# A change to a kernel

A Trainium2 kernel in raw Bass. Each change is traced through the code before it is run; then its result is given, and at the end why.

## The inputs

From the reference program:

~~~python
kernel_name = 'mk_cond_resid_d4_seqx_r8_8c8696'
~~~

The reference program's inputs, by name, type and shape:

~~~text
x: float32 [8, 256, 128]
cond_8: float32 [8, 8]
L0_cond_weight: float32 [8, 128, 128]
L0_cond_mask: float32 [128, 128]
L0_cond_bias: float32 [128]
L1_cond_W_base: float32 [128, 128]
L1_cond_b_base: float32 [128]
L1_cond_As: float32 [8, 16, 128]
L1_cond_Bs: float32 [8, 128, 16]
L2_cond_skill_gate: float32 [8, 128, 512]
L2_cond_skill_up: float32 [8, 128, 512]
L2_cond_skill_down: float32 [8, 512, 128]
L2_cond_shared_gate: float32 [128, 512]
L2_cond_shared_up: float32 [128, 512]
L2_cond_shared_down: float32 [512, 128]
L3_cond_W_up: float32 [8, 256, 128]
L3_cond_b_up: float32 [8, 256]
L3_cond_W_gate: float32 [8, 256, 128]
L3_cond_b_gate: float32 [8, 256]
L3_cond_W_down: float32 [8, 128, 256]
L3_cond_b_down: float32 [8, 128]
~~~

## The kernel

This version passes the check below. Parts that the changes do not touch are left out, as marked.

~~~python
from contextlib import ExitStack
import numpy as np
import concourse.bass as bass
from concourse import mybir
F32 = mybir.dt.float32
F32R = mybir.dt.float32r
I32 = mybir.dt.int32
ALU = mybir.AluOpType
ACT = mybir.ActivationFunctionType
AX_X = mybir.AxisListType.X
P = 128
B, S, D = 8, 256, 128
E = 8
RANK = 16
LORA_SCALE = 32.0 / RANK
I_MOE = 512
H_L3 = 256
TOKENS = B * S
PAIR = 2 * S
PAIRS = B // 2
SLAB = 3 * 256
SLAB_GU = 512
WIDE = 2 * SLAB_GU + 256
RAW_AT = SLAB_GU
DOWN_AT = 2 * SLAB_GU
HALVES = I_MOE // 256
SLABS_EXPERTS = E * HALVES
SLABS_L3 = E
MOE_LAYER_SCALE = 1.0 / 12
TBLK = D // RANK
UNITS_SHARED = PAIRS * 4
UNITS_ROUTED = B * 4
PREPS = UNITS_ROUTED + B
R0 = UNITS_SHARED
T0 = UNITS_SHARED + UNITS_ROUTED
W_SLOTS = 4
H_SLOTS = 4
DOWN_LAG = 3
ACC_AT = 2
ACC_BIAS = 2
WARM_UP = 4
HI_UNIT = {2: 0, 3: 1, 5: 2, 6: 3, 8: 4, 9: 5, 10: 6, 11: 7}
X2_AFTER_UNIT = {0: 1, 3: 2, 5: 3}
HI_L3_Q = {2 * e + 2: e for e in range(E)}
LO_L3_Q = {4 * k + 5: k for k in range(E // 2)}
BIAS_POOL_Q = 1
BIAS_DVE_Q = 8
POOL_SUMS = (0, 1, 2, 4)
FINISHED = (3, 5, 6, 7)
DMA = 16
C_COND = 0
C_ROW = C_COND + B * E
C_DIAG = C_ROW + B
C_RANK = C_DIAG + B * RANK
C_VECS = C_RANK + E
C_W = C_VECS + 2 + 5 * E
C_COLS = C_W + 4 * P
def build(nc, x_first, first_in, second_in, third_in, x_rest, slabs_moe, slabs_l3, slabs_shared, outT):
    with ExitStack() as ctx:
        def sb(name, shape, dt=F32):
            return ctx.enter_context(nc.sbuf_tensor(name, shape, dt))
        def bank(name):
            return ctx.enter_context(nc.psum_tensor(name, [P, 512], F32))
        def sem(name):
            return ctx.enter_context(nc.semaphore(name))
# ... lines 66 to 68 left out
        taken = [0]
        def early(*shape):
            n = int(np.prod(shape))
            at = taken[0]
            taken[0] += n
            part = scratch[:, at:at + n]
            return part if len(shape) == 1 else part.rearrange("p (a b) -> p a b", b=shape[1])
        x_res = sb("x_res", [P, TOKENS])
        cond_all = sb("cond_all", [P, C_COLS])
        second_sb = early(6, P)
        third_sb = early(4, P)
        zeros = early(S)
        cond_sb = cond_all[:, C_COND:C_ROW].rearrange("p (b e) -> p b e", e=E)
        cond_row = cond_all[:, C_ROW:C_DIAG]
        y_diag = cond_all[:, C_DIAG:C_RANK]
        rank_e = cond_all[:, C_RANK:C_VECS]
        lora_bT, mask = second_sb[:, 4, :], second_sb[:, 5, :]
        lora_a, w_baseT, ident, lora_aT = (third_sb[:, k, :] for k in range(4))
        w_l0_parts = [cond_all[:, C_W:C_COLS].rearrange("p (k o) -> p k o", o=P), second_sb[:, 0:4, :]]
        bias_l0, bias_l1 = cond_all[:, C_VECS:C_VECS + 1], cond_all[:, C_VECS + 1:C_VECS + 2]
        bias_l3 = cond_all[:, C_VECS + 2:C_W].rearrange("p (k e) -> p k e", e=E)
        cond_scaled = sb("cond_scaled", [P, B])
        lora_bw = early(B, P)
        base_i = early(P)
        a_bias_y = sb("a_bias_y", [P, B])
        w0_b = early(B, P)
        r1_b = early(B, P)
        m_b = early(B, P)
        c_b = sb("c_b", [P, B])
# ... lines 98 to 122 left out
        dn_hi = sb("dn_hi", [P, W_SLOTS, 256], F32R)
        dn_lo = sb("dn_lo", [P, W_SLOTS, 256], F32R)
        h_act = sb("h_act", [P, 2, 512])
        h_hi = sb("h_hi", [P, H_SLOTS, 512], F32R)
        h_lo = sb("h_lo", [P, H_SLOTS, 512], F32R)
        out_part = sb("out_part", [P, 2, S])
        table_first = sb("table_first", [P, 2])
        gate_ps = [bank("gate0"), bank("gate1")]
        up_ps = [bank("up0"), bank("up1"), bank("up2"), bank("up3")]
        acc_ps = ctx.enter_context(nc.psum_tensor("acc", [P, 2 * 512], F32))
        l3_up = [up_ps[0], up_ps[1], up_ps[3]]
        last_gate = [gate_ps[1][:, 0:S], gate_ps[0][:, 0:S]]
        last_up = [up_ps[1][:, 0:S], acc_ps[:, 512 + S:1024]]
        m_banks = [gate_ps[0][:, 0:S], gate_ps[1][:, 0:S], up_ps[1][:, 0:S], acc_ps[:, S:2 * S]]
        d_first, d_second, d_third, d_x, d_x_rest = (
            sem(n) for n in ("d_first", "d_second", "d_third", "d_x", "d_x_rest"))
        d_expert = [sem(f"d_expert{e}") for e in range(E)]
        d_l3 = [sem(f"d_l3_{k}") for k in range(E // 2)]
        d_gu = [sem(f"d_gu{k}") for k in range(W_SLOTS)]
        moe_hi, moe_lo = sem("moe_hi"), sem("moe_lo")
        l3_hi, l3_lo = sem("l3_hi"), sem("l3_lo")
        d_shared = [sem("d_shared0"), sem("d_shared1")]
        d_out = sem("d_out")
        dve_step, zeros_ready = sem("dve_step"), sem("zeros_ready")
        scaled_ready, bias_prod_ready = sem("scaled_ready"), sem("bias_prod_ready")
        bw_ready, base_ready = sem("bw_ready"), sem("base_ready")
# ... lines 149 to 153 left out
        w0_sum, lora_sum = sem("w0_sum"), sem("lora_sum")
        w0_ready, r1_ready = sem("w0_ready"), sem("r1_ready")
        m_sum, m_ready = sem("m_sum"), sem("m_ready")
        a_bias_sum, a_bias_ready, c_sum = sem("a_bias_sum"), sem("a_bias_ready"), sem("c_sum")
        x2_first_sum, x2_sum, x2_ready, x2_hi_half, x2_hi, x2_lo = (
            sem(n) for n in ("x2_first_sum", "x2_sum", "x2_ready", "x2_hi_half", "x2_hi", "x2_lo"))
        shift_ready, exp_ready, table_ready = sem("shift_ready"), sem("exp_ready"), sem("table_ready")
# ... lines 161 to 164 left out
        down_done = sem("down_done")
        acc_read = sem("acc_read")
        wd_hi_done, wd_lo_done = sem("wd_hi_done"), sem("wd_lo_done")
        biased, summed, finished = sem("biased"), sem("summed"), sem("finished")
        x3_hi, x3_lo = sem("x3_hi"), sem("x3_lo")
        block = ctx.enter_context(nc.Block())
        def acc(group, n):
            return acc_ps[:, bass.ds((group % 2) * 512, n)]
        def l3_acc(t):
            return (acc(0, S), acc(1, S), up_ps[2][:, 0:S], acc(0, S), up_ps[3][:, 0:S], gate_ps[1][:, 0:S],
                    gate_ps[0][:, 0:S], up_ps[0][:, 0:S])[t]
        def slab_of(engine, q):
            return engine.value_load(slab_at[0:1, bass.ds(q, 1)], min_val=0,
                                     max_val=(SLABS_EXPERTS + SLABS_L3 - 1) * WIDE)
        def slab_cols(at, offset, n):
            return slabs_flat[:, bass.ds(at + offset, n)]
        def hi_part(first, n):
            return slabs[:, first:first + n, 0:SLAB_GU]
        def raw_part(first, n):
            return slabs[:, first:first + n, RAW_AT:RAW_AT + SLAB_GU]
        def x2_ps(b):
            if b < 2:
                return up_ps[2 + b][:, 0:S]
            return acc_ps[:, 512 + (b % 2) * S:512 + (b % 2 + 1) * S]
        def h_of(u):
            return up_ps[u % 4][:] if u < T0 else l3_up[(u - T0) % 3][:]
        def rows(ap, b):
            return ap.unsqueeze(1).to_broadcast([P, b, ap.shape[-1]])
        slabs_flat = slabs[:].rearrange("p s w -> p (s w)")
        @block.sync
        def _(sp):
            sp.dma_start(cond_all[:, :], first_in).then_inc(d_first, DMA)
            sp.dma_start(second_sb[:, :, :], second_in).then_inc(d_second, DMA)
            sp.dma_start(third_sb[:, :, :], third_in).then_inc(d_third, DMA)
            sp.dma_start(x_res[:, 0:PAIR], x_first).then_inc(d_x, DMA)
            sp.dma_start(sh_raw[:, 0:SLAB], slabs_shared[0]).then_inc(d_shared[0], DMA)
            sp.dma_start(sh_raw[:, SLAB:], slabs_shared[1]).then_inc(d_shared[1], DMA)
            sp.dma_start(x_res[:, PAIR:], x_rest).then_inc(d_x_rest, DMA)
            for e in range(E):
                sp.dma_start(slabs[:, 2 * e:2 * e + 2, RAW_AT:], slabs_moe[:, 2 * e:2 * e + 2, :]).then_inc(d_expert[e], DMA)
            for k in range(E // 2):
                if k == 1:
                    sp.wait_ge(x2_sum, PAIRS - 1)
                first = SLABS_EXPERTS + 2 * k
                sp.dma_start(slabs[:, first:first + 2, RAW_AT:], slabs_l3[:, 2 * k:2 * k + 2, :]).then_inc(d_l3[k], DMA)
            sp.wait_ge(table_ready, 1)
            sp.wait_ge(moe_lo, E)
            for q in range(PREPS):
                if q == UNITS_ROUTED:
# ... lines 214 to 219 left out
            for t in (0, 1, 2, 3, 5, 6, 7):
                if t in POOL_SUMS:
                    sp.wait_ge(summed, POOL_SUMS.index(t) + 1)
                else:
                    sp.wait_ge(finished, FINISHED.index(t) + 1)
                at = slice(t * S, (t + 1) * S)
                sp.dma_start(outT[:, at], x_res[:, at]).then_inc(d_out, DMA)
            sp.wait_ge(d_out, B * DMA)
        @block.tensor
        def _(pe):
            def mm(out, lhsT, rhs, start, stop):
                return nc.tensor.matmul(out, lhsT, rhs, start=start, stop=stop)
            def split_product(out, a_hi, a_lo, b_hi, b_lo, start=True, stop=True):
                mm(out, a_hi, b_hi, start, False)
                mm(out, a_hi, b_lo, False, False)
                return mm(out, a_lo, b_hi, False, stop)
            pe.wait_ge(zeros_ready, 1)
            for _ in range(WARM_UP):
                mm(acc_ps[:, 0:S], zeros[:, 0:P], zeros[:], True, True)
            for k in range(2):
                pe.wait_ge((d_first, d_second)[k], DMA)
                for i in range(4):
                    last = mm(up_ps[2 + k][:, i * P:(i + 1) * P], w_l0_parts[k][:, i, :], y_diag, True, True)
                last.then_inc(w0_sum, 1)
            pe.wait_ge(d_third, DMA)
            def lora(out, first_b, n):
                mm(out, lora_a, lora_bw[:, first_b:first_b + n, :].rearrange("p b o -> p (b o)"),
                   True, True).then_inc(lora_sum, 1)
            pe.wait_ge(bw_ready, 1)
            lora(gate_ps[0][:, 0:S], 0, 2)
            mm(acc_ps[:, 512:512 + B], lora_aT, bias_l0.to_broadcast([P, B]), True, True).then_inc(a_bias_sum, 1)
            pe.wait_ge(bw_ready, 2)
            lora(gate_ps[1][:], 2, 4)
            def matrix(p):
                pe.wait_ge(r1_ready, (1, 3, 3, 3)[p])
                pe.wait_ge(w0_ready, 2)
                if p == 3:
                    pe.wait_ge(acc_read, ACC_BIAS)
                for b in (2 * p, 2 * p + 1):
                    at = (b % 2) * P
                    last = mm(m_banks[p][:, at:at + P], w0_b[:, b, :], r1_b[:, b, :], True, True)
                last.then_inc(m_sum, 1)
            matrix(0)
            pe.wait_ge(bw_ready, 3)
            lora(up_ps[1][:, 0:S], 6, 2)
            pe.wait_ge(base_ready, 1)
            pe.wait_ge(a_bias_ready, 1)
            mm(acc_ps[:, 0:B], base_i[:], bias_l0.to_broadcast([P, B]), True, False)
            mm(acc_ps[:, 0:B], lora_bT, a_bias_y[:], False, True).then_inc(c_sum, 1)
            pe.wait_ge(d_x, DMA)
            def first_x2():
                pe.wait_ge(m_ready, 1)
                for b in range(2):
                    mm(x2_ps(b), m_b[:, b, :], x_res[:, b * S:(b + 1) * S], True, True).then_inc(x2_first_sum, 1)
            def x2(p):
                pe.wait_ge(m_ready, p + 1)
                pe.wait_ge(d_x_rest, DMA)
                if p == 1:
                    pe.wait_ge(a_bias_ready, 1)
                else:
                    pe.wait_ge(x2_ready, p)
                    pe.wait_ge(x2_lo, p)
                for k in range(2):
                    b = 2 * p + k
                    last = mm(x2_ps(b), m_b[:, b, :],
                              x_res[:, b * S:(b + 1) * S], True, True)
                last.then_inc(x2_sum, 1)
            def gate_free(u):
                if u >= 2:
                    pe.wait_ge(act_done, u - 1 if u <= T0 + 1 else T0 + 2 * (u - 1 - T0))
            def up_free(u):
                if u in (2, 3):
                    pe.wait_ge(x2_ready, 1)
                    pe.wait_ge(x2_lo, 1)
                elif u >= T0:
                    pe.wait_ge(h_lo_done, (T0 - 3, T0 - 2, T0)[u - T0] if u < T0 + 3 else u - 2)
                elif u >= 4:
                    pe.wait_ge(h_lo_done, u - 3)
            def up_bank(u):
                return up_ps[u % 4] if u < T0 else l3_up[(u - T0) % 3]
            def shared_up(p, c):
                u = 4 * p + c
                gate_free(u)
                up_free(u)
                at = (c // 2) * SLAB + (c % 2) * P
                tok = bass.ds(p * PAIR, PAIR)
                for out, off, done in ((gate_ps[c % 2], 0, gate_ready), (up_ps[c], 256, up_ready)):
                    w = slice(at + off, at + off + P)
                    split_product(out[:], sh_hi[:, w], sh_lo[:, w], x_hi[:, tok], x_lo[:, tok]).then_inc(done, 1)
            def first_shared_up():
# ... lines 310 to 318 left out
                for out, w, done in parts:
                    mm(out[:], sh_hi[:, w], x_lo[:, 0:PAIR], False, True).then_inc(done, 1)
            def hidden_split(u):
                pe.wait_ge(h_hi_done, u + 1)
                pe.wait_ge(h_lo_done, u + 1)
            def acc_bank_free(group):
                pe.wait_ge(acc_read, group + 1)
            def shared_down(p, c):
                u = 4 * p + c
                hidden_split(u)
                if c == 0:
                    acc_bank_free(p)
                if u == 0:
                    pe.wait_ge(m_ready, PAIRS)
                if u == 4:
                    pe.wait_ge(x2_ready, PAIRS)
                    pe.wait_ge(x2_lo, PAIRS)
                at = (c // 2) * SLAB + SLAB_GU + (c % 2) * P
                w = slice(at, at + P)
                split_product(acc(p, 512), sh_hi[:, w], sh_lo[:, w], h_hi[:, c, :], h_lo[:, c, :],
                              c == 0, c == 3).then_inc(down_done, 1)
            def weights_here(q):
                pe.wait_ge(d_gu[q % W_SLOTS], (q // W_SLOTS + 1) * DMA)
            def gate_up_split(q, off):
                slot = q % W_SLOTS
                return (w_gu[:, slot, off:off + P], w_gu[:, slot, SLAB_GU + off:SLAB_GU + off + P])
# ... lines 345 to 354 left out
            def slab_down(u, q, out, start, stop):
                hidden_split(u)
                pe.wait_ge(wd_hi_done, q + 1)
                pe.wait_ge(wd_lo_done, q + 1)
                for c in range(2):
                    w = slice(c * P, (c + 1) * P)
                    h = slice(c * S, (c + 1) * S)
                    last = split_product(out, dn_hi[:, q % W_SLOTS, w], dn_lo[:, q % W_SLOTS, w],
                                         h_hi[:, u % H_SLOTS, h], h_lo[:, u % H_SLOTS, h],
                                         start and c == 0, stop and c == 1)
                last.then_inc(down_done, 1)
            def routed_down(q):
                b, j = q // 4, q % 4
                if j == 0:
                    acc_bank_free(PAIRS + b)
                slab_down(R0 + q, q, acc(b, S), j == 0, j == 3)
            first_x2()
            matrix(1)
            matrix(2)
# ... lines 374 to 377 left out
            for u in range(1, UNITS_SHARED):
                p, c = u // 4, u % 4
                if p == 0:
                    pe.wait_ge(sh_hi_ready, c // 2 + 1)
                    pe.wait_ge(sh_lo_ready, c // 2 + 1)
                    pe.wait_ge(m_ready, 3)
                if c == 0:
                    pe.wait_ge(x2_hi, p + 1)
                    pe.wait_ge(x2_lo, p + 1)
# ... lines 387 to 450 left out
        def _(act):
# ... lines 452 to 455 left out
            for group in ((0, 1), (2, 3, 4, 5), (6, 7)):
                for b in group:
                    last = nc.scalar.activation(lora_bw[:, b], lora_bT, ACT.Identity, scale=cond_scaled[:, b:b + 1])
                last.then_inc(bw_ready, 1)
            def round_shared(k):
                act.wait_ge(d_shared[k], DMA)
                at = slice(k * SLAB, (k + 1) * SLAB)
                nc.scalar.activation(sh_hi[:, at], sh_raw[:, at], ACT.Copy).then_inc(sh_hi_ready, 1)
            def round_x2(p):
                act.wait_ge(x2_sum, p)
                for b in (2 * p, 2 * p + 1):
                    last = nc.scalar.activation(x_hi[:, b * S:(b + 1) * S], x2_ps(b), ACT.Identity, bias=c_b[:, b:b + 1])
                last.then_inc(x2_hi, 1)
            round_shared(0)
            act.wait_ge(top2_ready, 1)
            act.wait_ge(zeros_ready, 2)
            nc.scalar.activation(exp_pick[:], shift_pick[:], ACT.Exp).then_inc(second_ready, 1)
            nc.scalar.activation(table_first[:, 0:1], cond_sb[:, 0, 0:1], ACT.Gelu_apprx_tanh)
            act.wait_ge(x2_first_sum, 1)
            act.wait_ge(acc_read, ACC_BIAS)
            nc.scalar.activation(x_hi[:, 0:S], x2_ps(0), ACT.Identity, bias=c_b[:, 0:1]).then_inc(x2_hi_half, 1)
            round_shared(1)
            def gelu(u):
                act.wait_ge(gate_ready, u + 1)
                if u >= 2:
                    act.wait_ge(prod_done, u - 1)
                nc.scalar.activation(h_act[:, u % 2, :], gate_ps[u % 2][:], ACT.Gelu_apprx_tanh).then_inc(act_done, 1)
            def round_h(u):
                act.wait_ge(prod_done, u + 1)
                if u >= H_SLOTS:
                    act.wait_ge(down_done, u + 1 - H_SLOTS)
                nc.scalar.activation(h_hi[:, u % H_SLOTS, :], h_of(u), ACT.Copy).then_inc(h_hi_done, 1)
            def round_expert(e):
                act.wait_ge(d_expert[e], DMA)
                nc.scalar.activation(hi_part(2 * e, 2).bitcast(F32R), raw_part(2 * e, 2), ACT.Copy).then_inc(moe_hi, 1)
            def round_l3(e):
                act.wait_ge(d_l3[e // 2], DMA)
                first = SLABS_EXPERTS + e
                nc.scalar.activation(hi_part(first, 1).bitcast(F32R), raw_part(first, 1), ACT.Copy).then_inc(l3_hi, 1)
            def round_down(q):
                at = slab_of(act, q)
                if q >= W_SLOTS:
                    act.wait_ge(down_done, R0 + q - W_SLOTS + 1)
                nc.scalar.activation(dn_hi[:, q % W_SLOTS, :], slab_cols(at, DOWN_AT, 256),
                                     ACT.Copy).then_inc(wd_hi_done, 1)
# ... lines 501 to 515 left out
            def add_bias(t):
                act.wait_ge(down_done, T0 + t + 1)
                if POOL_SUMS.index(t) >= 2:
                    act.wait_ge(summed, POOL_SUMS.index(t) - 1)
                nc.scalar.activation(out_part[:, POOL_SUMS.index(t) % 2, :], l3_acc(t), ACT.Identity,
                                     bias=bias_b[:, 4, t:t + 1]).then_inc(biased, 1)
# ... lines 522 to 553 left out
        def _(pool):
            steps = [0]
            def then(ins):
                steps[0] += 1
                ins.then_inc(pool_step, 1)
                pool.wait_ge(pool_step, steps[0])
            def over_e(ap):
                return ap.unsqueeze(2).to_broadcast([P, B, E])
            def lo_shared(k):
                at = slice(k * SLAB, (k + 1) * SLAB)
                pool.wait_ge(d_shared[k], DMA)
                pool.wait_ge(sh_hi_ready, k + 1)
                nc.gpsimd.tensor_tensor(sh_lo[:, at], sh_raw[:, at],
                                        sh_hi[:, at].bitcast(F32), ALU.subtract).then_inc(sh_lo_ready, 1)
            pool.wait_ge(top1_ready, 1)
            nc.gpsimd.tensor_tensor(shifted[:], cond_sb, over_e(top1[:]), ALU.subtract).then_inc(shift_ready, 1)
            pool.wait_ge(d_third, DMA)
            nc.gpsimd.tensor_tensor(base_i[:], ident, w_baseT, ALU.add).then_inc(base_ready, 1)
            pool.wait_ge(hit_ready, 1)
            nc.gpsimd.tensor_tensor(key[:], hit[:, 1], rows(rank_e, B), ALU.mult).then_inc(key_ready, 1)
            lo_shared(0)
            pool.wait_ge(first_ready, 1)
            table = slab_at[0:1, 0:UNITS_ROUTED].rearrange("p (b k h) -> p k b h", k=2, h=HALVES)
            for k in range(2):
# ... lines 578 to 580 left out
            nc.gpsimd.tensor_scalar(slab_at[0:1, UNITS_ROUTED:], first[0:1, 0], -float(WIDE),
                                    float((SLABS_EXPERTS + E) * WIDE), ALU.mult, ALU.add).then_inc(table_ready, 1)
            lo_shared(1)
            pool.wait_ge(second_ready, 1)
# ... lines 585 to 597 left out
            def lo_down(q):
                at = slab_of(pool, q)
                pool.wait_ge(wd_hi_done, q + 1)
                nc.gpsimd.tensor_tensor(dn_lo[:, q % W_SLOTS, :], slab_cols(at, DOWN_AT, 256),
                                        dn_hi[:, q % W_SLOTS, :].bitcast(F32), ALU.subtract).then_inc(wd_lo_done, 1)
            def lo_x3(b):
                pool.wait_ge(x3_hi, b + 1)
                at = slice(b * S, (b + 1) * S)
                nc.gpsimd.tensor_tensor(x_lo[:, at], x_res[:, at], x_hi[:, at].bitcast(F32),
                                        ALU.subtract).then_inc(x3_lo, 1)
            def lo_l3(k):
                pool.wait_ge(l3_hi, 2 * k + 2)
                first = SLABS_EXPERTS + 2 * k
                nc.gpsimd.tensor_tensor(raw_part(first, 2).bitcast(F32R), raw_part(first, 2), hi_part(first, 2),
                                        ALU.subtract).then_inc(l3_lo, 1)
# ... lines 613 to 623 left out
            def add_residual(t):
                pool.wait_ge(biased, POOL_SUMS.index(t) + 1)
                at = slice(t * S, (t + 1) * S)
                nc.gpsimd.tensor_tensor(x_res[:, at], out_part[:, POOL_SUMS.index(t) % 2, :], x_res[:, at],
                                        ALU.add).then_inc(summed, 1)
# ... lines 629 to 636 left out
        def _(dve):
            V = nc.vector
            steps = [0]
            def then(ins):
                steps[0] += 1
                ins.then_inc(dve_step, 1)
                dve.wait_ge(dve_step, steps[0])
            def over_e(ap):
                return ap.unsqueeze(2).to_broadcast([P, B, E])
            def choose_biases():
                then(V.tensor_reduce(bias_b[:], bias_prod[:], AX_X, ALU.add))
            V.memset(zeros[:], 0.0).then_inc(zeros_ready, 1)
            V.memset(shift_pick[:, 0], 0.0).then_inc(zeros_ready, 1)
            dve.wait_ge(d_first, DMA)
            V.tensor_scalar(cond_scaled[:], cond_row, LORA_SCALE, None, ALU.mult).then_inc(scaled_ready, 1)
            V.tensor_reduce(top1[:], cond_sb, AX_X, ALU.max).then_inc(top1_ready, 1)
            dve.wait_ge(top1_ready, 1)
            then(V.tensor_tensor(hit[:, 0], cond_sb, over_e(top1[:]), ALU.is_equal))
            then(V.tensor_tensor(key[:], hit[:, 0], rows(rank_e, B), ALU.mult))
            then(V.tensor_reduce(first[:, 0], key[:], AX_X, ALU.max))
            then(V.tensor_tensor(one_hot[:], rows(rank_e, B), over_e(first[:, 0]), ALU.is_equal))
            dve.wait_ge(d_second, DMA)
            def mask_w0(k):
                dve.wait_ge(w0_sum, k + 1)
                kk = slice(4 * k, 4 * k + 4)
                V.tensor_tensor(
                    w0_b[:].rearrange("o b (k t) -> o k b t", t=RANK)[:, kk],
                    up_ps[2 + k][:].rearrange("o (k b t) -> o k b t", k=4, t=RANK),
                    mask.rearrange("o (k t) -> o k t", t=RANK)[:, kk].unsqueeze(2).to_broadcast([P, 4, B, RANK]),
                    ALU.mult).then_inc(w0_ready, 1)
            mask_w0(0)
            dve.wait_ge(shift_ready, 1)
            then(V.scalar_tensor_tensor(rest[:], one_hot[:], -3.0e38, shifted[:], ALU.mult, ALU.add))
            V.tensor_reduce(shift_pick[:, 1], rest[:], AX_X, ALU.max).then_inc(top2_ready, 1)
            dve.wait_ge(top2_ready, 1)
            V.tensor_tensor(hit[:, 1], rest[:], over_e(shift_pick[:, 1]), ALU.is_equal).then_inc(hit_ready, 1)
            mask_w0(1)
            dve.wait_ge(base_ready, 1)
            def add_base(k, first_b, n, bank):
                dve.wait_ge(lora_sum, k + 1)
                V.tensor_tensor(r1_b[:, first_b:first_b + n, :], bank.rearrange("c (b o) -> c b o", b=n),
                                rows(base_i[:], n), ALU.add).then_inc(r1_ready, 1)
            def combine(k):
                dve.wait_ge(m_sum, k + 1)
                bb = slice(2 * k, 2 * k + 2)
                V.tensor_tensor(m_b[:, bb, :], m_banks[k].rearrange("c (b o) -> c b o", b=2),
                                r1_b[:, bb, :], ALU.add).then_inc(m_ready, 1)
            add_base(0, 0, 2, gate_ps[0][:, 0:S])
            dve.wait_ge(a_bias_sum, 1)
            V.tensor_tensor(a_bias_y[:], acc_ps[:, 512:512 + B], cond_scaled[:], ALU.mult).then_inc(a_bias_ready, 1)
            add_base(1, 2, 4, gate_ps[1][:])
            dve.wait_ge(r1_ready, 1)
            combine(0)
            add_base(2, 6, 2, up_ps[1][:, 0:S])
            dve.wait_ge(key_ready, 1)
            V.tensor_reduce(first[:, 1], key[:], AX_X, ALU.max).then_inc(first_ready, 1)
            dve.wait_ge(c_sum, 1)
            V.tensor_scalar(c_b[:], acc_ps[:, 0:B], bias_l1, None, ALU.add).then_inc(acc_read, ACC_BIAS)
            dve.wait_ge(acc_read, ACC_BIAS)
            dve.wait_ge(x2_first_sum, 2)
            V.tensor_scalar(x_hi[:, S:2 * S], x2_ps(1), c_b[:, 1:2], None, ALU.add).then_inc(x2_hi, 1)
            def split_x2(p):
                dve.wait_ge(x2_hi, p + 1)
                for b in (2 * p, 2 * p + 1):
                    at = slice(b * S, (b + 1) * S)
                    last = V.scalar_tensor_tensor(x_lo[:, at], x2_ps(b), c_b[:, b:b + 1], x_hi[:, at].bitcast(F32),
                                                  ALU.add, ALU.subtract)
                last.then_inc(x2_lo, 1)
            def keep_x2(p):
                for b in (2 * p, 2 * p + 1):
                    at = slice(b * S, (b + 1) * S)
                    last = V.tensor_scalar(x_res[:, at], x2_ps(b), c_b[:, b:b + 1], None, ALU.add)
                last.then_inc(x2_ready, 1)
            dve.wait_ge(x2_hi_half, 1)
            split_x2(0)
            dve.wait_ge(r1_ready, 3)
            combine(1)
            combine(2)
            keep_x2(0)
            def lo_h(u):
                dve.wait_ge(h_hi_done, u + 1)
                V.tensor_tensor(h_lo[:, u % H_SLOTS, :], h_of(u),
                                h_hi[:, u % H_SLOTS, :].bitcast(F32), ALU.subtract).then_inc(h_lo_done, 1)
            def product(u, weight=None):
                k = u % 2
                dve.wait_ge(act_done, u + 1)
                dve.wait_ge(up_ready, u + 1)
                if weight is None:
                    ins = V.tensor_tensor(h_of(u), h_act[:, k, :], h_of(u), ALU.mult)
                else:
                    ins = V.scalar_tensor_tensor(h_of(u), h_act[:, k, :], weight, h_of(u), ALU.mult, ALU.mult)
                ins.then_inc(prod_done, 1)
            def add_acc(group, n, down):
                at = slice(group * n, (group + 1) * n)
                dve.wait_ge(down_done, down)
                V.tensor_tensor(x_res[:, at], acc(group, n), x_res[:, at], ALU.add).then_inc(acc_read, 1)
            def round_x3(b):
                dve.wait_ge(acc_read, ACC_BIAS + PAIRS + b + 1)
                at = slice(b * S, (b + 1) * S)
                V.tensor_copy(x_hi[:, at], x_res[:, at]).then_inc(x3_hi, 1)
            def weigh():
                dve.wait_ge(exp_ready, 1)
                then(V.tensor_reduce(exp_sum[:], expd[:], AX_X, ALU.add))
                V.reciprocal(exp_sum[:], exp_sum[:]).then_inc(sum_ready, 1)
            def normalise():
                dve.wait_ge(total_ready, 1)
                V.reciprocal(w_sum[:], w_sum[:]).then_inc(scale_ready, 1)
# ... lines 744 to 760 left out
            for q in range(UNITS_ROUTED):
# ... lines 762 to 767 left out
                if j == ACC_AT:
                    if b == 0:
                        add_acc(PAIRS - 1, PAIR, R0)
                    else:
                        add_acc(b - 1, S, R0 + 4 * b)
                if j == 3 and b > 0:
                    round_x3(b - 1)
            def finish(t):
                dve.wait_ge(down_done, T0 + t + 1)
                at = slice(t * S, (t + 1) * S)
                V.scalar_tensor_tensor(x_res[:, at], l3_acc(t), bias_b[:, 4, t:t + 1], x_res[:, at],
                                       ALU.add, ALU.add).then_inc(finished, 1)
            for t in range(B - 1):
                u = T0 + t
                dve.wait_ge(up_ready, u + 1)
                for c in range(2):
                    dve.wait_ge(act_done, T0 + 2 * t + c + 1)
                    at = slice(c * S, (c + 1) * S)
                    last = V.scalar_tensor_tensor(h_of(u)[:, at], h_of(u)[:, at], bias_b[:, 2 + c, t:t + 1],
                                                  h_act[:, t % 2, at], ALU.add, ALU.mult)
                last.then_inc(prod_done, 1)
                lo_h(u - 1)
                if t == ACC_AT:
                    add_acc(B - 1, S, T0)
                if t == ACC_AT + 1:
                    round_x3(B - 1)
            finish(3)
            t = B - 1
            u = T0 + t
            for c in range(2):
                dve.wait_ge(act_done, T0 + 2 * t + c + 1)
                dve.wait_ge(up_ready, u + 1 + c)
                at = slice(c * S, (c + 1) * S)
                V.scalar_tensor_tensor(last_up[c], last_up[c], bias_b[:, 2 + c, t:t + 1],
                                       h_act[:, t % 2, at], ALU.add, ALU.mult).then_inc(prod_done, 1)
                if c == 0:
                    lo_h(u - 1)
# ... lines 805 to 811 left out
def cond_layout(cond, vecs, w_l0):
    p = np.arange(P)
    c = np.zeros((P, C_COLS), np.float32)
    c[:, C_COND:C_ROW] = cond.reshape(1, B * E)
    c[:, C_ROW:C_DIAG] = cond.T[p // RANK]
    diag = c[:, C_DIAG:C_RANK].reshape(P, B, RANK)
    diag[p, :, p % RANK] = cond.T[p // RANK]
    c[:, C_DIAG:C_RANK] = diag.reshape(P, B * RANK)
    c[:, C_RANK:C_VECS] = E - np.arange(E)
    c[:, C_VECS:C_W] = vecs
    c[:, C_W:] = w_l0.reshape(P, 4 * P)
    return c
def kernel(x, cond_8, L0_cond_weight, L0_cond_mask, L0_cond_bias, L1_cond_W_base, L1_cond_b_base,
           L1_cond_As, L1_cond_Bs, L2_cond_skill_gate, L2_cond_skill_up, L2_cond_skill_down,
           L2_cond_shared_gate, L2_cond_shared_up, L2_cond_shared_down, L3_cond_W_up, L3_cond_b_up,
           L3_cond_W_gate, L3_cond_b_gate, L3_cond_W_down, L3_cond_b_down):
    import concourse.bacc as bacc
    from concourse.bass_utils import run_bass_kernel_spmd
    a = np.asarray
    cat = np.concatenate
    def moe_slabs(gate, up, down):
        n = gate.shape[0]
        cols = [w.reshape(n, D, HALVES, 256).transpose(1, 0, 2, 3) for w in (gate, up)]
        rows = down.reshape(n, HALVES, 2, P, D).transpose(3, 0, 1, 2, 4).reshape(P, n, HALVES, 2 * D)
        return cat([*cols, rows], axis=3).reshape(P, n * HALVES, SLAB)
    up3, gate3 = (a(w).transpose(2, 0, 1) for w in (L3_cond_W_up, L3_cond_W_gate))
    down3 = a(L3_cond_W_down).transpose(2, 0, 1).reshape(2, P, E, D).transpose(1, 2, 0, 3).reshape(P, E, 2 * D)
    slabs_moe = moe_slabs(a(L2_cond_skill_gate), a(L2_cond_skill_up), a(L2_cond_skill_down))
    slabs_l3 = cat([up3, gate3, down3], axis=2)
    slabs_shared = moe_slabs(a(L2_cond_shared_gate)[None], a(L2_cond_shared_up)[None],
                             a(L2_cond_shared_down)[None]).reshape(P, HALVES * SLAB)
    w_l0 = a(L0_cond_weight).reshape(E, D, TBLK, RANK).transpose(0, 3, 2, 1).reshape(P, TBLK, D)
    second = cat([w_l0[:, 4:], a(L1_cond_Bs).transpose(0, 2, 1).reshape(P, 1, D), a(L0_cond_mask)[:, None]], axis=1)
    third = np.stack([a(L1_cond_As).reshape(P, D), a(L1_cond_W_base).T, np.eye(P, dtype=np.float32),
                      a(L1_cond_As).reshape(P, D).T], axis=1)
    chunks = [a(v).reshape(E, 2, P).transpose(2, 1, 0).reshape(P, 2 * E) for v in (L3_cond_b_up, L3_cond_b_gate)]
    vecs = cat([a(L0_cond_bias)[:, None], a(L1_cond_b_base)[:, None], *chunks, a(L3_cond_b_down).T], axis=1)
    xT = a(x).transpose(2, 0, 1).reshape(P, TOKENS)
    data = {
        "x_first": xT[:, 0:PAIR], "x_rest": xT[:, PAIR:], "first_in": cond_layout(a(cond_8), vecs, w_l0[:, 0:4]),
        "second_in": second, "third_in": third,
        "slabs_moe": slabs_moe, "slabs_l3": slabs_l3, "slabs_shared": slabs_shared.reshape(P, HALVES, SLAB).transpose(1, 0, 2),
    }
    data = {k: np.ascontiguousarray(v) for k, v in data.items()}
    nc = bacc.Bacc("TRN2", target_bir_lowering=False, num_devices=1, dynamic_dma_scratch_size=1024)
    args = {k: nc.dram_tensor(k, v.shape, F32, kind="ExternalInput").ap() for k, v in data.items()}
    outT = nc.dram_tensor("outT", (P, TOKENS), F32, kind="ExternalOutput").ap()
    build(nc, outT=outT, **args)
    r = run_bass_kernel_spmd(nc, [data], core_ids=[0])
    got = r.results[0]["outT"]
    return np.ascontiguousarray(got.reshape(P, B, S).transpose(1, 2, 0))
~~~

## The check

Each version is built for the chip and then run in the instruction-level simulator with its race detector on. The run must end, and the outputs must be finite and agree with the reference within bounds. A version can fail by a data race, a semaphore race, a deadlock, NaN or inf, wrong values, a read of memory that it has not written, or a refusal by the build. The simulator fills memory that was never written with NaN and refuses most reads of bytes that still belong to an earlier tile.

## Change 1, to the kernel above

~~~diff
--- before.py
+++ after.py
@@ -38,7 +38,7 @@
 DOWN_LAG = 3
 ACC_AT = 2
 ACC_BIAS = 2
-WARM_UP = 4
+WARM_UP = (256, 256, 128)
 HI_UNIT = {2: 0, 3: 1, 5: 2, 6: 3, 8: 4, 9: 5, 10: 6, 11: 7}
 X2_AFTER_UNIT = {0: 1, 3: 2, 5: 3}
 HI_L3_Q = {2 * e + 2: e for e in range(E)}
@@ -54,8 +54,8 @@
 C_RANK = C_DIAG + B * RANK
 C_VECS = C_RANK + E
 C_W = C_VECS + 2 + 5 * E
-C_COLS = C_W + 4 * P
-def build(nc, x_first, first_in, second_in, third_in, x_rest, slabs_moe, slabs_l3, slabs_shared, outT):
+C_COLS = C_W + 2 * P
+def build(nc, x_first, first_in, second_in, third_in, fourth_in, x_rest, slabs_moe, slabs_l3, slabs_shared, outT):
     with ExitStack() as ctx:
         def sb(name, shape, dt=F32):
             return ctx.enter_context(nc.sbuf_tensor(name, shape, dt))
@@ -75,16 +75,19 @@
             return part if len(shape) == 1 else part.rearrange("p (a b) -> p a b", b=shape[1])
         x_res = sb("x_res", [P, TOKENS])
         cond_all = sb("cond_all", [P, C_COLS])
-        second_sb = early(6, P)
+        second_sb = early(5, P)
         third_sb = early(4, P)
-        zeros = early(S)
+        fourth_sb = early(3, P)
+        zeros = early(P)
         cond_sb = cond_all[:, C_COND:C_ROW].rearrange("p (b e) -> p b e", e=E)
         cond_row = cond_all[:, C_ROW:C_DIAG]
         y_diag = cond_all[:, C_DIAG:C_RANK]
         rank_e = cond_all[:, C_RANK:C_VECS]
-        lora_bT, mask = second_sb[:, 4, :], second_sb[:, 5, :]
-        lora_a, w_baseT, ident, lora_aT = (third_sb[:, k, :] for k in range(4))
-        w_l0_parts = [cond_all[:, C_W:C_COLS].rearrange("p (k o) -> p k o", o=P), second_sb[:, 0:4, :]]
+        lora_bT, mask, lora_a = second_sb[:, 4, :], third_sb[:, 2, :], third_sb[:, 3, :]
+        w_baseT, ident, lora_aT = (fourth_sb[:, k, :] for k in range(3))
+        w_l0_blocks = [cond_all[:, C_W + k * P:C_W + (k + 1) * P] for k in range(2)]
+        w_l0_blocks += [second_sb[:, k, :] for k in range(4)]
+        w_l0_blocks += [third_sb[:, k, :] for k in range(2)]
         bias_l0, bias_l1 = cond_all[:, C_VECS:C_VECS + 1], cond_all[:, C_VECS + 1:C_VECS + 2]
         bias_l3 = cond_all[:, C_VECS + 2:C_W].rearrange("p (k e) -> p k e", e=E)
         cond_scaled = sb("cond_scaled", [P, B])
@@ -123,8 +126,8 @@
         dn_hi = sb("dn_hi", [P, W_SLOTS, 256], F32R)
         dn_lo = sb("dn_lo", [P, W_SLOTS, 256], F32R)
         h_act = sb("h_act", [P, 2, 512])
-        h_hi = sb("h_hi", [P, H_SLOTS, 512], F32R)
-        h_lo = sb("h_lo", [P, H_SLOTS, 512], F32R)
+        h_pair = sb("h_pair", [P, H_SLOTS, 2, 512], F32R)
+        h_hi, h_lo = h_pair[:, :, 0, :], h_pair[:, :, 1, :]
         out_part = sb("out_part", [P, 2, S])
         table_first = sb("table_first", [P, 2])
         gate_ps = [bank("gate0"), bank("gate1")]
@@ -134,15 +137,15 @@
         last_gate = [gate_ps[1][:, 0:S], gate_ps[0][:, 0:S]]
         last_up = [up_ps[1][:, 0:S], acc_ps[:, 512 + S:1024]]
         m_banks = [gate_ps[0][:, 0:S], gate_ps[1][:, 0:S], up_ps[1][:, 0:S], acc_ps[:, S:2 * S]]
-        d_first, d_second, d_third, d_x, d_x_rest = (
-            sem(n) for n in ("d_first", "d_second", "d_third", "d_x", "d_x_rest"))
+        d_first, d_second, d_third, d_fourth, d_x, d_x_rest = (
+            sem(n) for n in ("d_first", "d_second", "d_third", "d_fourth", "d_x", "d_x_rest"))
         d_expert = [sem(f"d_expert{e}") for e in range(E)]
         d_l3 = [sem(f"d_l3_{k}") for k in range(E // 2)]
         d_gu = [sem(f"d_gu{k}") for k in range(W_SLOTS)]
         moe_hi, moe_lo = sem("moe_hi"), sem("moe_lo")
         l3_hi, l3_lo = sem("l3_hi"), sem("l3_lo")
         d_shared = [sem("d_shared0"), sem("d_shared1")]
-        d_out = sem("d_out")
+        d_out, half_added = sem("d_out"), sem("half_added")
         dve_step, zeros_ready = sem("dve_step"), sem("zeros_ready")
         scaled_ready, bias_prod_ready = sem("scaled_ready"), sem("bias_prod_ready")
         bw_ready, base_ready = sem("bw_ready"), sem("base_ready")
@@ -154,6 +157,7 @@
         w0_sum, lora_sum = sem("w0_sum"), sem("lora_sum")
         w0_ready, r1_ready = sem("w0_ready"), sem("r1_ready")
         m_sum, m_ready = sem("m_sum"), sem("m_ready")
+        r1_first, m_first_sum, m_first = sem("r1_first"), sem("m_first_sum"), sem("m_first")
         a_bias_sum, a_bias_ready, c_sum = sem("a_bias_sum"), sem("a_bias_ready"), sem("c_sum")
         x2_first_sum, x2_sum, x2_ready, x2_hi_half, x2_hi, x2_lo = (
             sem(n) for n in ("x2_first_sum", "x2_sum", "x2_ready", "x2_hi_half", "x2_hi", "x2_lo"))
@@ -196,6 +200,7 @@
             sp.dma_start(cond_all[:, :], first_in).then_inc(d_first, DMA)
             sp.dma_start(second_sb[:, :, :], second_in).then_inc(d_second, DMA)
             sp.dma_start(third_sb[:, :, :], third_in).then_inc(d_third, DMA)
+            sp.dma_start(fourth_sb[:, :, :], fourth_in).then_inc(d_fourth, DMA)
             sp.dma_start(x_res[:, 0:PAIR], x_first).then_inc(d_x, DMA)
             sp.dma_start(sh_raw[:, 0:SLAB], slabs_shared[0]).then_inc(d_shared[0], DMA)
             sp.dma_start(sh_raw[:, SLAB:], slabs_shared[1]).then_inc(d_shared[1], DMA)
@@ -234,32 +239,42 @@
                 mm(out, a_hi, b_lo, False, False)
                 return mm(out, a_lo, b_hi, False, stop)
             pe.wait_ge(zeros_ready, 1)
-            for _ in range(WARM_UP):
-                mm(acc_ps[:, 0:S], zeros[:, 0:P], zeros[:], True, True)
-            for k in range(2):
-                pe.wait_ge((d_first, d_second)[k], DMA)
-                for i in range(4):
-                    last = mm(up_ps[2 + k][:, i * P:(i + 1) * P], w_l0_parts[k][:, i, :], y_diag, True, True)
-                last.then_inc(w0_sum, 1)
-            pe.wait_ge(d_third, DMA)
+            for n in WARM_UP:
+                mm(acc_ps[:, 0:n], zeros[:], zeros[:, 0:1].to_broadcast([P, n]), True, True)
+            for k in range(TBLK):
+                if k == 0:
+                    pe.wait_ge(d_first, DMA)
+                elif k == 2:
+                    pe.wait_ge(d_second, DMA)
+                elif k == 6:
+                    pe.wait_ge(d_third, DMA)
+                block_sum = mm(up_ps[2 + k // 4][:, (k % 4) * P:(k % 4 + 1) * P], w_l0_blocks[k], y_diag, True, True)
+                if k % 4 == 3:
+                    block_sum.then_inc(w0_sum, 1)
             def lora(out, first_b, n):
                 mm(out, lora_a, lora_bw[:, first_b:first_b + n, :].rearrange("p b o -> p (b o)"),
                    True, True).then_inc(lora_sum, 1)
             pe.wait_ge(bw_ready, 1)
             lora(gate_ps[0][:, 0:S], 0, 2)
+            pe.wait_ge(d_fourth, DMA)
             mm(acc_ps[:, 512:512 + B], lora_aT, bias_l0.to_broadcast([P, B]), True, True).then_inc(a_bias_sum, 1)
             pe.wait_ge(bw_ready, 2)
             lora(gate_ps[1][:], 2, 4)
+            def first_matrix():
+                pe.wait_ge(w0_ready, 2)
+                for b in range(2):
+                    pe.wait_ge(r1_first, b + 1)
+                    mm(m_banks[0][:, b * P:(b + 1) * P], w0_b[:, b, :], r1_b[:, b, :], True, True).then_inc(m_first_sum, 1)
             def matrix(p):
-                pe.wait_ge(r1_ready, (1, 3, 3, 3)[p])
-                pe.wait_ge(w0_ready, 2)
+                pe.wait_ge(r1_ready, 2)
+                pe.wait_ge(w0_ready, 4)
                 if p == 3:
                     pe.wait_ge(acc_read, ACC_BIAS)
                 for b in (2 * p, 2 * p + 1):
                     at = (b % 2) * P
                     last = mm(m_banks[p][:, at:at + P], w0_b[:, b, :], r1_b[:, b, :], True, True)
                 last.then_inc(m_sum, 1)
-            matrix(0)
+            first_matrix()
             pe.wait_ge(bw_ready, 3)
             lora(up_ps[1][:, 0:S], 6, 2)
             pe.wait_ge(base_ready, 1)
@@ -268,11 +283,11 @@
             mm(acc_ps[:, 0:B], lora_bT, a_bias_y[:], False, True).then_inc(c_sum, 1)
             pe.wait_ge(d_x, DMA)
             def first_x2():
-                pe.wait_ge(m_ready, 1)
                 for b in range(2):
+                    pe.wait_ge(m_first, b + 1)
                     mm(x2_ps(b), m_b[:, b, :], x_res[:, b * S:(b + 1) * S], True, True).then_inc(x2_first_sum, 1)
             def x2(p):
-                pe.wait_ge(m_ready, p + 1)
+                pe.wait_ge(m_ready, p)
                 pe.wait_ge(d_x_rest, DMA)
                 if p == 1:
                     pe.wait_ge(a_bias_ready, 1)
@@ -329,7 +344,7 @@
                 if c == 0:
                     acc_bank_free(p)
                 if u == 0:
-                    pe.wait_ge(m_ready, PAIRS)
+                    pe.wait_ge(m_ready, PAIRS - 1)
                 if u == 4:
                     pe.wait_ge(x2_ready, PAIRS)
                     pe.wait_ge(x2_lo, PAIRS)
@@ -367,7 +382,20 @@
                 b, j = q // 4, q % 4
                 if j == 0:
                     acc_bank_free(PAIRS + b)
-                slab_down(R0 + q, q, acc(b, S), j == 0, j == 3)
+                hidden_split(R0 + q)
+                pe.wait_ge(wd_hi_done, q + 1)
+                pe.wait_ge(wd_lo_done, q + 1)
+                slot = (R0 + q) % H_SLOTS
+                def both(c, start, stop):
+                    w, h = slice(c * P, (c + 1) * P), slice(c * S, (c + 1) * S)
+                    return mm(acc(b, 512), dn_hi[:, q % W_SLOTS, w], h_pair[:, slot, :, h], start, stop)
+                def low(c):
+                    w, h = slice(c * P, (c + 1) * P), slice(c * S, (c + 1) * S)
+                    mm(acc(b, S), dn_lo[:, q % W_SLOTS, w], h_hi[:, slot, h], False, False)
+                both(0, j == 0, False)
+                low(0)
+                low(1)
+                both(1, False, j == 3).then_inc(down_done, 1)
             first_x2()
             matrix(1)
             matrix(2)
@@ -380,7 +408,7 @@
                 if p == 0:
                     pe.wait_ge(sh_hi_ready, c // 2 + 1)
                     pe.wait_ge(sh_lo_ready, c // 2 + 1)
-                    pe.wait_ge(m_ready, 3)
+                    pe.wait_ge(m_ready, 2)
                 if c == 0:
                     pe.wait_ge(x2_hi, p + 1)
                     pe.wait_ge(x2_lo, p + 1)
@@ -466,11 +494,11 @@
                 for b in (2 * p, 2 * p + 1):
                     last = nc.scalar.activation(x_hi[:, b * S:(b + 1) * S], x2_ps(b), ACT.Identity, bias=c_b[:, b:b + 1])
                 last.then_inc(x2_hi, 1)
-            round_shared(0)
             act.wait_ge(top2_ready, 1)
             act.wait_ge(zeros_ready, 2)
             nc.scalar.activation(exp_pick[:], shift_pick[:], ACT.Exp).then_inc(second_ready, 1)
             nc.scalar.activation(table_first[:, 0:1], cond_sb[:, 0, 0:1], ACT.Gelu_apprx_tanh)
+            round_shared(0)
             act.wait_ge(x2_first_sum, 1)
             act.wait_ge(acc_read, ACC_BIAS)
             nc.scalar.activation(x_hi[:, 0:S], x2_ps(0), ACT.Identity, bias=c_b[:, 0:1]).then_inc(x2_hi_half, 1)
@@ -567,7 +595,7 @@
                                         sh_hi[:, at].bitcast(F32), ALU.subtract).then_inc(sh_lo_ready, 1)
             pool.wait_ge(top1_ready, 1)
             nc.gpsimd.tensor_tensor(shifted[:], cond_sb, over_e(top1[:]), ALU.subtract).then_inc(shift_ready, 1)
-            pool.wait_ge(d_third, DMA)
+            pool.wait_ge(d_fourth, DMA)
             nc.gpsimd.tensor_tensor(base_i[:], ident, w_baseT, ALU.add).then_inc(base_ready, 1)
             pool.wait_ge(hit_ready, 1)
             nc.gpsimd.tensor_tensor(key[:], hit[:, 1], rows(rank_e, B), ALU.mult).then_inc(key_ready, 1)
@@ -655,43 +683,49 @@
             then(V.tensor_tensor(key[:], hit[:, 0], rows(rank_e, B), ALU.mult))
             then(V.tensor_reduce(first[:, 0], key[:], AX_X, ALU.max))
             then(V.tensor_tensor(one_hot[:], rows(rank_e, B), over_e(first[:, 0]), ALU.is_equal))
-            dve.wait_ge(d_second, DMA)
-            def mask_w0(k):
+            dve.wait_ge(d_third, DMA)
+            def mask_w0(k, first_b, n):
                 dve.wait_ge(w0_sum, k + 1)
                 kk = slice(4 * k, 4 * k + 4)
                 V.tensor_tensor(
-                    w0_b[:].rearrange("o b (k t) -> o k b t", t=RANK)[:, kk],
-                    up_ps[2 + k][:].rearrange("o (k b t) -> o k b t", k=4, t=RANK),
-                    mask.rearrange("o (k t) -> o k t", t=RANK)[:, kk].unsqueeze(2).to_broadcast([P, 4, B, RANK]),
+                    w0_b[:].rearrange("o b (k t) -> o k b t", t=RANK)[:, kk, first_b:first_b + n],
+                    up_ps[2 + k][:].rearrange("o (k b t) -> o k b t", k=4, t=RANK)[:, :, first_b:first_b + n],
+                    mask.rearrange("o (k t) -> o k t", t=RANK)[:, kk].unsqueeze(2).to_broadcast([P, 4, n, RANK]),
                     ALU.mult).then_inc(w0_ready, 1)
-            mask_w0(0)
+            mask_w0(0, 0, 2)
             dve.wait_ge(shift_ready, 1)
             then(V.scalar_tensor_tensor(rest[:], one_hot[:], -3.0e38, shifted[:], ALU.mult, ALU.add))
             V.tensor_reduce(shift_pick[:, 1], rest[:], AX_X, ALU.max).then_inc(top2_ready, 1)
             dve.wait_ge(top2_ready, 1)
             V.tensor_tensor(hit[:, 1], rest[:], over_e(shift_pick[:, 1]), ALU.is_equal).then_inc(hit_ready, 1)
-            mask_w0(1)
+            mask_w0(1, 0, 2)
             dve.wait_ge(base_ready, 1)
             def add_base(k, first_b, n, bank):
                 dve.wait_ge(lora_sum, k + 1)
                 V.tensor_tensor(r1_b[:, first_b:first_b + n, :], bank.rearrange("c (b o) -> c b o", b=n),
                                 rows(base_i[:], n), ALU.add).then_inc(r1_ready, 1)
             def combine(k):
-                dve.wait_ge(m_sum, k + 1)
+                dve.wait_ge(m_sum, k)
                 bb = slice(2 * k, 2 * k + 2)
                 V.tensor_tensor(m_b[:, bb, :], m_banks[k].rearrange("c (b o) -> c b o", b=2),
                                 r1_b[:, bb, :], ALU.add).then_inc(m_ready, 1)
-            add_base(0, 0, 2, gate_ps[0][:, 0:S])
+            dve.wait_ge(lora_sum, 1)
+            for b in range(2):
+                V.tensor_tensor(r1_b[:, b, :], gate_ps[0][:, b * P:(b + 1) * P], base_i[:], ALU.add).then_inc(r1_first, 1)
             dve.wait_ge(a_bias_sum, 1)
             V.tensor_tensor(a_bias_y[:], acc_ps[:, 512:512 + B], cond_scaled[:], ALU.mult).then_inc(a_bias_ready, 1)
+            mask_w0(0, 2, 6)
+            dve.wait_ge(r1_first, 2)
+            for b in range(2):
+                dve.wait_ge(m_first_sum, b + 1)
+                V.tensor_tensor(m_b[:, b, :], m_banks[0][:, b * P:(b + 1) * P], r1_b[:, b, :], ALU.add).then_inc(m_first, 1)
+            mask_w0(1, 2, 6)
             add_base(1, 2, 4, gate_ps[1][:])
-            dve.wait_ge(r1_ready, 1)
-            combine(0)
+            dve.wait_ge(c_sum, 1)
+            V.tensor_scalar(c_b[:], acc_ps[:, 0:B], bias_l1, None, ALU.add).then_inc(acc_read, ACC_BIAS)
             add_base(2, 6, 2, up_ps[1][:, 0:S])
             dve.wait_ge(key_ready, 1)
             V.tensor_reduce(first[:, 1], key[:], AX_X, ALU.max).then_inc(first_ready, 1)
-            dve.wait_ge(c_sum, 1)
-            V.tensor_scalar(c_b[:], acc_ps[:, 0:B], bias_l1, None, ALU.add).then_inc(acc_read, ACC_BIAS)
             dve.wait_ge(acc_read, ACC_BIAS)
             dve.wait_ge(x2_first_sum, 2)
             V.tensor_scalar(x_hi[:, S:2 * S], x2_ps(1), c_b[:, 1:2], None, ALU.add).then_inc(x2_hi, 1)
@@ -709,7 +743,7 @@
                 last.then_inc(x2_ready, 1)
             dve.wait_ge(x2_hi_half, 1)
             split_x2(0)
-            dve.wait_ge(r1_ready, 3)
+            dve.wait_ge(r1_ready, 2)
             combine(1)
             combine(2)
             keep_x2(0)
@@ -730,6 +764,12 @@
                 at = slice(group * n, (group + 1) * n)
                 dve.wait_ge(down_done, down)
                 V.tensor_tensor(x_res[:, at], acc(group, n), x_res[:, at], ALU.add).then_inc(acc_read, 1)
+            def add_halves(b, down):
+                at = slice(b * S, (b + 1) * S)
+                dve.wait_ge(down_done, down)
+                V.tensor_tensor(x_res[:, at], acc(b, 512)[:, S:2 * S], x_res[:, at], ALU.add).then_inc(half_added, 1)
+                dve.wait_ge(half_added, b + 1)
+                V.tensor_tensor(x_res[:, at], acc(b, S), x_res[:, at], ALU.add).then_inc(acc_read, 1)
             def round_x3(b):
                 dve.wait_ge(acc_read, ACC_BIAS + PAIRS + b + 1)
                 at = slice(b * S, (b + 1) * S)
@@ -769,7 +809,7 @@
                     if b == 0:
                         add_acc(PAIRS - 1, PAIR, R0)
                     else:
-                        add_acc(b - 1, S, R0 + 4 * b)
+                        add_halves(b - 1, R0 + 4 * b)
                 if j == 3 and b > 0:
                     round_x3(b - 1)
             def finish(t):
@@ -788,7 +828,7 @@
                 last.then_inc(prod_done, 1)
                 lo_h(u - 1)
                 if t == ACC_AT:
-                    add_acc(B - 1, S, T0)
+                    add_halves(B - 1, T0)
                 if t == ACC_AT + 1:
                     round_x3(B - 1)
             finish(3)
@@ -819,7 +859,7 @@
     c[:, C_DIAG:C_RANK] = diag.reshape(P, B * RANK)
     c[:, C_RANK:C_VECS] = E - np.arange(E)
     c[:, C_VECS:C_W] = vecs
-    c[:, C_W:] = w_l0.reshape(P, 4 * P)
+    c[:, C_W:] = w_l0.reshape(P, 2 * P)
     return c
 def kernel(x, cond_8, L0_cond_weight, L0_cond_mask, L0_cond_bias, L1_cond_W_base, L1_cond_b_base,
            L1_cond_As, L1_cond_Bs, L2_cond_skill_gate, L2_cond_skill_up, L2_cond_skill_down,
@@ -841,15 +881,16 @@
     slabs_shared = moe_slabs(a(L2_cond_shared_gate)[None], a(L2_cond_shared_up)[None],
                              a(L2_cond_shared_down)[None]).reshape(P, HALVES * SLAB)
     w_l0 = a(L0_cond_weight).reshape(E, D, TBLK, RANK).transpose(0, 3, 2, 1).reshape(P, TBLK, D)
-    second = cat([w_l0[:, 4:], a(L1_cond_Bs).transpose(0, 2, 1).reshape(P, 1, D), a(L0_cond_mask)[:, None]], axis=1)
-    third = np.stack([a(L1_cond_As).reshape(P, D), a(L1_cond_W_base).T, np.eye(P, dtype=np.float32),
-                      a(L1_cond_As).reshape(P, D).T], axis=1)
+    as_, base = a(L1_cond_As).reshape(P, D), a(L1_cond_W_base).T
+    second = cat([w_l0[:, 2:6], a(L1_cond_Bs).transpose(0, 2, 1).reshape(P, 1, D)], axis=1)
+    third = cat([w_l0[:, 6:], a(L0_cond_mask)[:, None], as_[:, None]], axis=1)
+    fourth = np.stack([base, np.eye(P, dtype=np.float32), as_.T], axis=1)
     chunks = [a(v).reshape(E, 2, P).transpose(2, 1, 0).reshape(P, 2 * E) for v in (L3_cond_b_up, L3_cond_b_gate)]
     vecs = cat([a(L0_cond_bias)[:, None], a(L1_cond_b_base)[:, None], *chunks, a(L3_cond_b_down).T], axis=1)
     xT = a(x).transpose(2, 0, 1).reshape(P, TOKENS)
     data = {
-        "x_first": xT[:, 0:PAIR], "x_rest": xT[:, PAIR:], "first_in": cond_layout(a(cond_8), vecs, w_l0[:, 0:4]),
-        "second_in": second, "third_in": third,
+        "x_first": xT[:, 0:PAIR], "x_rest": xT[:, PAIR:], "first_in": cond_layout(a(cond_8), vecs, w_l0[:, 0:2]),
+        "second_in": second, "third_in": third, "fourth_in": fourth,
         "slabs_moe": slabs_moe, "slabs_l3": slabs_l3, "slabs_shared": slabs_shared.reshape(P, HALVES, SLAB).transpose(1, 0, 2),
     }
     data = {k: np.ascontiguousarray(v) for k, v in data.items()}
~~~

### Trace

**Step 1. Hunks in diff order.**
- `WARM_UP` becomes widths 256, 256, 128. `C_COLS` drops by 2P. `build` gains `fourth_in`.
- The `early` pieces in this hunk are now 5+4+3+1 = 13P columns, against 6+4+2 = 12P. `cond_all` shrinks by 2P. `w_l0_blocks` lists eight [P,128] blocks.
- `h_hi`, `h_lo` become views of `h_pair`.
- New semaphores: `d_fourth`, `half_added`, `r1_first`, `m_first_sum`, `m_first`. A new DMA fills `fourth_sb`.
- PE: eight w0 matmuls into `up_ps[2]`, `up_ps[3]`. `first_matrix` writes gate0. `matrix`, `first_x2`, `x2`, `shared_down` have new wait values.
- PE: `routed_down` uses 512 columns of an acc bank.
- ACT: `round_shared(0)` moves. Pool waits on `d_fourth`.
- DVE: `mask_w0` is split by conditioning rows, the first r1/m products are per row, the `c_b` write moves up, and `add_halves` is added.
- Host: the inputs are repacked.

**Step 2. Input packing.** `cond_all` holds `w_l0[:, 0:2]`, second holds 2:6 plus Bs, third holds 6:8 plus mask and As, and fourth holds base, identity and As transposed. The views match: `lora_bT` is second index 4, `mask` third 2, `lora_a` third 3, and the fourth order is `w_baseT, ident, lora_aT`. PE waits `d_first` at k=0, `d_second` at k=2 and `d_third` at k=6. Bs is read by ACT in `lora_bw`, whose opening lines (452 to 455) are left out, and it still arrives under `d_second`. `lora_a` is read by PE after `d_third`, `lora_aT` after `d_fourth`. The packing closes.

**Step 3. Warm-up.** zeros is now [P,128]. The rhs `zeros[:, 0:1].to_broadcast([P, n])` gives 128 partitions by n columns, the same form that `bias_l0.to_broadcast` already uses. `zeros_ready` 1 covers the memset.

**Step 4. w0 sums.** k=0..3 fill `up_ps[2]` and k=3 raises `w0_sum` to 1. k=4..7 fill `up_ps[3]` and k=7 raises it to 2. `mask_w0(0,0,2)` waits for 1 and reads bank up2, while PE can be writing up3, a different bank. This ordering is sound.

**Step 5. Can the new waits deadlock?** DVE order: mask(0,0,2) gives `w0_ready` 1, mask(1,0,2) gives 2, then `lora_sum` 1, two r1 adds, `a_bias_sum`, `a_bias_y`, mask(0,2,6) giving 3, the two m sums, mask(1,2,6) giving 4. PE reaches lora 0 and the a_bias product before `first_matrix`, which needs `w0_ready` 2 and `r1_first` 1 and 2. Lora 1 needs only `bw_ready` 2. Every value is reached, so this chain moves.

**Step 6. Bank gate0 in `first_matrix`.** For b=0, PE waits `r1_first` 1, then writes `m_banks[0][:, 0:128]`, which is gate0. Does DVE still use gate0 then? The add for b=1 reads `gate_ps[0][:, 128:256]` and only its completion brings `r1_first` to 2. PE is permitted to start at 1. The columns are disjoint, but both are in one bank over all 128 partitions. The Trainium skill's PSUM page says that two engines on the same bank and quadrant at once collide even at disjoint columns. What may delay PE is `lora(gate_ps[1][:], 2, 4)` and its waits, and these depend on ACT and DMA, not on the DVE add. So this conflict is permitted, depending on timing.

**Step 7. The same bank on the way back.** DVE waits `m_first_sum` 1 for b=0 and reads gate0 columns 0:128. PE's b=1 matmul writes gate0 columns 128:256 and raises `m_first_sum` to 2 only when finished. Nothing orders the DVE read of b=0 after the b=1 write. If `r1_first` is already 2, PE issues b=1 directly behind b=0, so the two accesses can easily coincide. This is a second bank conflict.

**Step 8. Banks up2 and up3 against `first_x2`.** `x2_ps(0)` is `up_ps[2][:, 0:256]` and `x2_ps(1)` is `up_ps[3][:, 0:256]`. For b=0 PE waits `m_first` 1. The last reader of up2, mask(0,2,6), is issued before that sum on DVE, whose queue is strict FIFO, and `w0_ready` counts are not waited here. `m_first` 1 is raised when that sum has completed, behind the mask, which leaves little doubt about a finished read.

For b=1 PE waits `m_first` 2 and writes up3 columns 0:256. The reader is `mask_w0(1, 2, 6)`: `up_ps[3]` viewed as (k b t), b from 2 to 7, so columns 32..127 of each 128-column block. DVE issues it after the loop that raises `m_first` to 2. PE's permission is thus given before this read has begun.

Does another PE wait close it? The PE lines between `first_matrix` and this matmul wait `bw_ready` 3, `base_ready` 1, `a_bias_ready` 1 and `d_x`. All come from ACT, Pool, a DVE instruction issued before the mask, or a DMA. `w0_ready` 4 is waited for only from `matrix(1)` on, after `first_x2()`. No line orders the two. They touch identical bytes: columns 32..127 and 160..255.

**Step 9. Is it closed by luck of timing?** The semaphore that frees the matmul fires exactly as DVE moves to the mask, so the accesses run side by side whenever PE has reached its wait. If PE is later, the order still has no edge. A detector that follows semaphore edges finds this read and write unordered on every schedule. Beforehand, `mask_w0(1)` stood ahead of `combine(0)`, which raised `m_ready`, so that order has been lost.

**Step 10. `combine`, `matrix`, `x2`.** `r1_ready` now counts only add_base 1 and 2, total 2. `m_sum` counts matrix 1..3 and `combine(k)` waits k. `m_ready` ends at 3 = PAIRS - 1, and `x2(p)` waits p. The shifts agree.

**Step 11. `routed_down`.** `both` multiplies `dn_hi` by high and low halves into columns 0:256 and 256:512; `low` adds `dn_lo` times high into 0:256. `start` is set only on j=0, c=0, and covers all 512 columns. `add_halves` adds both halves, with `half_added` b+1 between: b=0 waits for 1, b=7 for 8. 512 fp32 fill one bank. The rhs is [P,2,256] against a [P,512] output; the counts agree, and the Trainium skill does not say whether the builder objects to the shapes.

**Step 12. Remaining places.** The `early` area grows by 512 bytes per partition while `cond_all` shrinks by 1024; the size of `scratch` is in the lines left out. `first_shared_up` is partly left out and starts after `first_x2`, so it cannot repair step 8.

**Step 13. Weighing.** No deadlock or certain build refusal appears. The steps 6 and 7 conflicts on gate0 are met first in time and depend on overlap. The step 8 race on up3 has no ordering edge at all. Corrupted w0 rows for b≥2 could follow, but the detector should speak first. The forecast is a data race.

Verdict before the run: it fails with a data race (chance of passing: 4 in 100).

### Result

The version failed with a data race.

~~~text
PsumBankConflict: PSUM bank conflict (core 0): PE WRITE(gate0) and the earlier DVE READ(gate0) both use PSUM bank 0, partitions 0-31, and nothing orders them: the earlier instruction is DVE instruction #15 and engine PE is only synchronized with DVE instructions through #14.
Prior Instruction I-3853 : DVE TensorTensor out=[dt.float32@slabs_set+28288:[[30720, 128], [1, 128]]] in=[dt.float32@gate0_set+128:[[512, 128], [1, 128]], dt.float32@slabs_set+27008:[[30720, 128], [1, 128]]] op=AluOpType.add  update:S[r1_first]++1
Current Instruction I-712 :  PE Matmult wait:S[r1_first]>=1 out=[dt.float32@gate0_set:[[512, 128], [1, 128]]] in=[dt.float32@slabs_set+28160:[[30720, 128], [1, 128]], dt.float32@slabs_set+27136:[[30720, 128], [1, 128]]] start_tensor_calc=True stop_tensor_calc=True tile_size=(128, 128) tile_position=(0, 0)  update:S[m_first_sum]++1
~~~

## Trying a fix

Step 6 found this: PE I-712 writes gate0 after r1_first 1, while DVE #15 (I-3853) still reads gate0+128 and PE knows DVE through #14. A repair can order whole-bank phases. The unordered accesses in steps 7 and 8 can get the same treatment at m_first_sum and w0_ready.

~~~diff
--- before.py
+++ after.py
@@ -263,6 +263,6 @@
             def first_matrix():
                 pe.wait_ge(w0_ready, 2)
+                pe.wait_ge(r1_first, 2)
                 for b in range(2):
-                    pe.wait_ge(r1_first, b + 1)
                     mm(m_banks[0][:, b * P:(b + 1) * P], w0_b[:, b, :], r1_b[:, b, :], True, True).then_inc(m_first_sum, 1)
             def matrix(p):
@@ -286,4 +286,5 @@
                 for b in range(2):
                     pe.wait_ge(m_first, b + 1)
+                    pe.wait_ge(w0_ready, 3 + b)
                     mm(x2_ps(b), m_b[:, b, :], x_res[:, b * S:(b + 1) * S], True, True).then_inc(x2_first_sum, 1)
             def x2(p):
@@ -717,6 +718,6 @@
             mask_w0(0, 2, 6)
             dve.wait_ge(r1_first, 2)
+            dve.wait_ge(m_first_sum, 2)
             for b in range(2):
-                dve.wait_ge(m_first_sum, b + 1)
                 V.tensor_tensor(m_b[:, b, :], m_banks[0][:, b * P:(b + 1) * P], r1_b[:, b, :], ALU.add).then_inc(m_first, 1)
             mask_w0(1, 2, 6)
~~~

Both DVE additions now finish before PE rewrites gate0, and both products finish before DVE reads them. PE also waits for each masked bank before first_x2 rewrites it. The added counts are reachable: DVE issues both later masks without needing first_x2, so no cycle appears. The remaining risk lies in left-out lines and in the shifted scratch layout or 512-column down products, which this fault may have hidden. A pass is likely. Chance of passing: 86 in 100.

The patched version passed the check.

The run confirms that the three edits pass together; none was tested alone, and the patched version was not run on a chip. They cure the shared-bank accesses in steps 6 to 8. The waits give up the overlap of row 0's product with row 1's addition, and of row 0's combination with row 1's product. The row 0 value of `w0_ready, 3 + b` adds nothing: `m_first` 1 already follows `mask_w0(0, 2, 6)` on DVE.

## Why change 1 failed

The deciding rule comes from the Trainium skill's PSUM page: two engines on one bank and quadrant at once collide, even in disjoint columns, so accesses need ordering by bank and quadrant.

The passing kernel had one `add_base(0, 0, 2, ...)` for both rows, `r1_ready` 1 before both products, and one `m_sum` increment after the last product before `combine(0)` read.

A chip would be harmed when the accesses overlap: the page gives PSUM_COLLISION, status 1004 and wrong read data. How often these two overlap was not measured.

The trace in hindsight. The forecast before the change's run was right. Step 6 decided it, naming exactly the reported pair.

Step 13 is false in its contrast. It says the gate0 conflicts "depend on overlap" while up3 "has no ordering edge at all"; the gate0 pair has no edge either, and the message reports it on that ground.

Steps 7 and 8 hold by the code in finding two further unordered pairs. No run reported either one, since the first run stopped earlier and the patched version orders both.

The pass of the patched version settles the doubts in step 11 about operand shapes and in step 12 about `scratch` space for this build. Step 12 touched left-out lines.

To carry over. When one PSUM instruction over several rows is split into per-row instructions with per-row semaphore counts, check for each released row whether the other engine may still read or write the same bank and quadrant for another row, disjoint columns included.
